# FFN activation scratch in DRAM made double-buffered, with its write semaphore split in two and the SP queue's write and read order rearranged

A Trainium2 kernel in raw Bass, reviewed for correctness before it was run.

## The reference

~~~python
import numpy as np
import jax
import jax.numpy as jnp
def _softmax(x, axis=-1):
    return jax.nn.softmax(x, axis=axis)
def _gelu(x):
    return jax.nn.gelu(x, approximate=True)
def _silu(x):
    return jax.nn.silu(x)
def _sigmoid(x):
    return jax.nn.sigmoid(x)
def _layernorm(x, axis=-1, eps=1e-05):
    m = jnp.mean(x, axis=axis, keepdims=True)
    v = jnp.var(x, axis=axis, keepdims=True)
    return (x - m) / jnp.sqrt(v + eps)
def _scatter_add(tgt, idx, src, axis=0):
    return tgt.at[idx].add(src)
def _segment_sum(src, seg, n):
    return jax.ops.segment_sum(src, seg, n)
kernel_name = 'mk_hybrid_d1_jaxref_r8_db9910'
def setup_inputs(seed: int=0):
    np.random.seed(seed)
    _w = jnp.asarray
    def _L0_attn_a_setup():
        import jax, jax.numpy as jnp
        import numpy as np
        D_MODEL = 256
        NUM_HEADS = 16
        DK = D_MODEL // NUM_HEADS
        key = jax.random.key(seed)
        kx, kq, kk, kv, ko = jax.random.split(key, 5)
        s = 1.0 / np.sqrt(D_MODEL)
        return {'x': jax.random.normal(kx, (4, 256, D_MODEL), dtype=jnp.float32), 'Wq': jax.random.normal(kq, (D_MODEL, D_MODEL), dtype=jnp.float32) * s, 'Wk': jax.random.normal(kk, (D_MODEL, D_MODEL), dtype=jnp.float32) * s, 'Wv': jax.random.normal(kv, (D_MODEL, D_MODEL), dtype=jnp.float32) * s, 'Wo': jax.random.normal(ko, (D_MODEL, D_MODEL), dtype=jnp.float32) * s}
    _L0_attn_a_in = _L0_attn_a_setup()
    def _L0_attn_b_setup():
        import jax, jax.numpy as jnp
        import numpy as np
        B, L, H, NH = (2, 256, 256, 16)
        K = H // NH
        EPS = 1e-05
        SCALE = K ** (-0.5)
        def _gla(q, k, v, g):
            def step(S, xs):
                q_t, k_t, v_t, g_t = xs
                S = jnp.exp(g_t)[:, :, None] * S + k_t[:, :, None] * v_t[:, None, :]
                o_t = jnp.einsum('bk,bkv->bv', q_t, S)
                return (S, o_t)
            S0 = jnp.zeros((q.shape[0], q.shape[2], v.shape[2]), dtype=q.dtype)
            xs = (jnp.swapaxes(q, 0, 1), jnp.swapaxes(k, 0, 1), jnp.swapaxes(v, 0, 1), jnp.swapaxes(g, 0, 1))
            _, o = jax.lax.scan(step, S0, xs)
            return jnp.swapaxes(o, 0, 1)
        key = jax.random.key(seed)
        k0, k1, k2, k3, k4 = jax.random.split(key, 5)
        std = 0.02
        return {'hidden_states': jax.random.normal(k0, (B, L, H), dtype=jnp.float32), 'Wq': jax.random.normal(k1, (K, H), dtype=jnp.float32) * std, 'Wk': jax.random.normal(k2, (K, H), dtype=jnp.float32) * std, 'Wog': jax.random.normal(k3, (H, H), dtype=jnp.float32) * std, 'Wig': jax.random.normal(k4, (H, H), dtype=jnp.float32) * std, 'g_weight': jnp.ones((H,), dtype=jnp.float32)}
    _L0_attn_b_in = _L0_attn_b_setup()
    def _L0_ffn_setup():
        import jax, jax.numpy as jnp
        import numpy as np
        HIDDEN = 256
        INTER = 1024
        COMPRESSION = 128.9
        def _n_ctrl(out_size, in_size):
            return max(16, int(out_size * in_size / COMPRESSION))
        def _catmull_rom_grid(n_ctrl, n_samples):
            t = np.linspace(0.0, n_ctrl - 1.0, n_samples, dtype=np.float64)
            i = np.clip(np.floor(t).astype(np.int64), 0, n_ctrl - 2)
            f = (t - i).astype(np.float32)
            idx = np.stack([np.clip(i + k, 0, n_ctrl - 1) for k in (-1, 0, 1, 2)], axis=0)
            return (jnp.asarray(idx.astype(np.int32)), jnp.asarray(f))
        def spline_reconstruct(control_points, out_size, in_size):
            n = out_size * in_size
            idx, f = _catmull_rom_grid(control_points.shape[0], n)
            p0, p1, p2, p3 = (control_points[idx[0]], control_points[idx[1]], control_points[idx[2]], control_points[idx[3]])
            f2 = f * f
            f3 = f2 * f
            w = 0.5 * (2.0 * p1 + (p2 - p0) * f + (2.0 * p0 - 5.0 * p1 + 4.0 * p2 - p3) * f2 + (3.0 * p1 - p0 - 3.0 * p2 + p3) * f3)
            return w.reshape(out_size, in_size)
        key = jax.random.key(seed)
        k0, k1, k2, k3 = jax.random.split(key, 4)
        hidden_states = jax.random.normal(k0, (4, 256, HIDDEN), dtype=jnp.float32)
        gate_cp = jax.random.normal(k1, (_n_ctrl(INTER, HIDDEN),), dtype=jnp.float32) * 0.02
        up_cp = jax.random.normal(k2, (_n_ctrl(INTER, HIDDEN),), dtype=jnp.float32) * 0.02
        down_cp = jax.random.normal(k3, (_n_ctrl(HIDDEN, INTER),), dtype=jnp.float32) * 0.02
        return {'hidden_states': hidden_states, 'gate_cp': gate_cp, 'up_cp': up_cp, 'down_cp': down_cp}
    _L0_ffn_in = _L0_ffn_setup()
    _d = {'L0_attn_a_x': _L0_attn_a_in['x'], 'L0_attn_a_Wq': _L0_attn_a_in['Wq'], 'L0_attn_a_Wk': _L0_attn_a_in['Wk'], 'L0_attn_a_Wv': _L0_attn_a_in['Wv'], 'L0_attn_a_Wo': _L0_attn_a_in['Wo'], 'L0_attn_b_Wq': _L0_attn_b_in['Wq'], 'L0_attn_b_Wk': _L0_attn_b_in['Wk'], 'L0_attn_b_Wog': _L0_attn_b_in['Wog'], 'L0_attn_b_Wig': _L0_attn_b_in['Wig'], 'L0_attn_b_g_weight': _L0_attn_b_in['g_weight'], 'L0_ffn_gate_cp': _L0_ffn_in['gate_cp'], 'L0_ffn_up_cp': _L0_ffn_in['up_cp'], 'L0_ffn_down_cp': _L0_ffn_in['down_cp']}
    _x0 = _d['L0_attn_a_x']
    _d['L0_attn_a_x'] = jax.random.normal(jax.random.fold_in(jax.random.key(seed), 1), (16, 256, 256), dtype=_x0.dtype)
    del _x0
    return _d
def reference(L0_attn_a_x, L0_attn_a_Wq, L0_attn_a_Wk, L0_attn_a_Wv, L0_attn_a_Wo, L0_attn_b_Wq, L0_attn_b_Wk, L0_attn_b_Wog, L0_attn_b_Wig, L0_attn_b_g_weight, L0_ffn_gate_cp, L0_ffn_up_cp, L0_ffn_down_cp):
    def _L0_attn_a_ref(x, Wq, Wk, Wv, Wo):
        import jax, jax.numpy as jnp
        import numpy as np
        D_MODEL = 256
        NUM_HEADS = 16
        DK = D_MODEL // NUM_HEADS
        B, S, D = x.shape
        H, dk = (NUM_HEADS, DK)
        q = (x @ Wq.T).reshape(B, S, H, dk).transpose(0, 2, 1, 3)
        k = (x @ Wk.T).reshape(B, S, H, dk).transpose(0, 2, 1, 3)
        v = (x @ Wv.T).reshape(B, S, H, dk).transpose(0, 2, 1, 3)
        scores = jnp.einsum('bhqd,bhkd->bhqk', q, k) / jnp.sqrt(jnp.float32(dk))
        causal = jnp.tril(jnp.ones((S, S), dtype=bool))
        scores = jnp.where(causal, scores, jnp.finfo(scores.dtype).min)
        probs = jax.nn.softmax(scores, axis=-1)
        attn = jnp.einsum('bhqk,bhkd->bhqd', probs, v)
        attn = attn.transpose(0, 2, 1, 3).reshape(B, S, D)
        return attn @ Wo.T
    def _L0_attn_b_ref(hidden_states, Wq, Wk, Wog, Wig, g_weight):
        import jax, jax.numpy as jnp
        import numpy as np
        B, L, H, NH = (2, 256, 256, 16)
        K = H // NH
        EPS = 1e-05
        SCALE = K ** (-0.5)
        def _gla(q, k, v, g):
            def step(S, xs):
                q_t, k_t, v_t, g_t = xs
                S = jnp.exp(g_t)[:, :, None] * S + k_t[:, :, None] * v_t[:, None, :]
                o_t = jnp.einsum('bk,bkv->bv', q_t, S)
                return (S, o_t)
            S0 = jnp.zeros((q.shape[0], q.shape[2], v.shape[2]), dtype=q.dtype)
            xs = (jnp.swapaxes(q, 0, 1), jnp.swapaxes(k, 0, 1), jnp.swapaxes(v, 0, 1), jnp.swapaxes(g, 0, 1))
            _, o = jax.lax.scan(step, S0, xs)
            return jnp.swapaxes(o, 0, 1)
        x = hidden_states
        q = x @ Wq.T
        k_sig = jax.nn.sigmoid(x @ Wk.T)
        q = jax.nn.silu(q) * SCALE
        gf = jax.nn.log_sigmoid(-k_sig)
        o = _gla(q, k_sig, x, gf)
        go = o @ Wog.T + x @ Wig.T
        rms = o * jax.lax.rsqrt(jnp.mean(o * o, axis=-1, keepdims=True) + EPS) * g_weight
        return rms * go * jax.nn.sigmoid(go)
    def _L0_ffn_ref(hidden_states, gate_cp, up_cp, down_cp):
        import jax, jax.numpy as jnp
        import numpy as np
        HIDDEN = 256
        INTER = 1024
        COMPRESSION = 128.9
        def _n_ctrl(out_size, in_size):
            return max(16, int(out_size * in_size / COMPRESSION))
        def _catmull_rom_grid(n_ctrl, n_samples):
            t = np.linspace(0.0, n_ctrl - 1.0, n_samples, dtype=np.float64)
            i = np.clip(np.floor(t).astype(np.int64), 0, n_ctrl - 2)
            f = (t - i).astype(np.float32)
            idx = np.stack([np.clip(i + k, 0, n_ctrl - 1) for k in (-1, 0, 1, 2)], axis=0)
            return (jnp.asarray(idx.astype(np.int32)), jnp.asarray(f))
        def spline_reconstruct(control_points, out_size, in_size):
            n = out_size * in_size
            idx, f = _catmull_rom_grid(control_points.shape[0], n)
            p0, p1, p2, p3 = (control_points[idx[0]], control_points[idx[1]], control_points[idx[2]], control_points[idx[3]])
            f2 = f * f
            f3 = f2 * f
            w = 0.5 * (2.0 * p1 + (p2 - p0) * f + (2.0 * p0 - 5.0 * p1 + 4.0 * p2 - p3) * f2 + (3.0 * p1 - p0 - 3.0 * p2 + p3) * f3)
            return w.reshape(out_size, in_size)
        gate_w = spline_reconstruct(gate_cp, INTER, HIDDEN)
        up_w = spline_reconstruct(up_cp, INTER, HIDDEN)
        down_w = spline_reconstruct(down_cp, HIDDEN, INTER)
        gate = jnp.einsum('bsh,ih->bsi', hidden_states, gate_w)
        up = jnp.einsum('bsh,ih->bsi', hidden_states, up_w)
        inter = jax.nn.silu(gate) * up
        return jnp.einsum('bsi,hi->bsh', inter, down_w)
    x = L0_attn_a_x
    x = x + _L0_attn_a_ref(_layernorm(x, axis=-1), L0_attn_a_Wq, L0_attn_a_Wk, L0_attn_a_Wv, L0_attn_a_Wo)
    x = x + _L0_ffn_ref(_layernorm(x, axis=-1), L0_ffn_gate_cp, L0_ffn_up_cp, L0_ffn_down_cp)
    x = x + _L0_attn_b_ref(_layernorm(x, axis=-1), L0_attn_b_Wq, L0_attn_b_Wk, L0_attn_b_Wog, L0_attn_b_Wig, L0_attn_b_g_weight)
    x = x + _L0_ffn_ref(_layernorm(x, axis=-1), L0_ffn_gate_cp, L0_ffn_up_cp, L0_ffn_down_cp)
    return x
_drawn_inputs = setup_inputs
def setup_inputs(seed=0):
    import zlib
    import numpy as np
    out = dict(_drawn_inputs(seed))
    spreads = {'L0_attn_b_g_weight': (1.0, 0.2)}
    factors = {'L0_attn_b_Wog': 2.934}
    for name, (base, spread) in spreads.items():
        noise = np.random.default_rng([zlib.crc32(name.encode()), seed]).standard_normal(out[name].shape)
        drawn = base * np.exp(spread * noise) if base else spread * noise
        out[name] = jnp.asarray(drawn.astype(out[name].dtype))
    for name, factor in factors.items():
        out[name] = (out[name] * factor).astype(out[name].dtype)
    return out
~~~

## The kernel before

This version passed the check below.

Parts that the change does not touch are left out, as marked.

~~~python
from contextlib import ExitStack
import numpy as np
import concourse.bass as bass
from concourse import mybir
ACT = mybir.ActivationFunctionType
ALU = mybir.AluOpType
AX = mybir.AxisListType
F32 = mybir.dt.float32
F32R = mybir.dt.float32r
BF16 = mybir.dt.bfloat16
P = 128
B = 16
S = 256
D = 256
NT = B * S // P
TB = S // P
CT = D // P
H = 16
DK = D // H
HH = 8
NP = H // 2
EPS = 1e-5
NEG = -3.0e38
INTER = 1024
MT = INTER // P
N_CTRL = 2033
WIN = 6
FRONT = 2
BACK = 3
N_CP = FRONT + N_CTRL + BACK
NF = 42
NFX = 3 * NF
NB = 14
FSTEP = P + 1
FROWS = 3 * FSTEP
KG = 16
GROUPS = (0, 16, 32, 64, 96)
CROSS = 48
NEAR = (64, 96)
GR = 112
AM = 3 * P
GROW = 2.0 ** 60
BIG = 3.0e38
LEAD = 2
LAG = 4
WDN = D + 4
HALF = 64
K_S = 3 * DK
K_ST = K_S + 2
PR = HH // 2
# ... lines 51 to 54 left out
def spline_features():
# ... lines 56 to 64 left out
    ]
    rows = np.arange(n) // D
    base = 127 * (rows // 64) + 2 * (rows % 64) - FRONT
    phi = np.zeros((n, WIN))
    for k in range(4):
        m = np.clip(i + k - 1, 0, N_CTRL - 1) - base
        assert m.min() >= 0 and m.max() < WIN
        np.add.at(phi, (np.arange(n), m), coef[k])
    phi = phi.reshape(INTER, D, WIN)
    feat = np.zeros((MT, NF, D + 1))
    psi = np.zeros((P, MT, NF, WIN))
    for m in range(MT):
        a = KG * m
        for s in range(NB):
            feat[m, s, a + 2 + s] = 1.0
            feat[m, NB + s, a + KG * MT + 3 + s] = 1.0
        pieces, single = ((0, a + 2), (a + 17, a + 131), (a + 146, D)), (a + 16, a + 145)
        if m == MT - 1:
            pieces, single = ((0, 114), (130, 243)), (128, 129)
        at = 2 * NB
        for lo, hi in pieces:
            v = np.polynomial.legendre.legvander((2 * np.arange(lo, hi) - (lo + hi - 1)) / (hi - lo),
# ... lines 87 to 96 left out
    feat = feat[:, :, :D]
    moments = np.zeros((MT, KG, D))
    moments[:, 0:NB] = feat[:, 2 * NB:]
    moments = moments.reshape(MT * KG, CT, P).transpose(2, 1, 0)
    return (psi.reshape(P, MT * NF * WIN).astype(np.float32),
            np.ascontiguousarray(feat.transpose(1, 0, 2).reshape(NF, MT * D).astype(np.float32)),
            np.ascontiguousarray(moments.astype(np.float32)))
def decay_starts():
    w = np.zeros((GR, 2, S), np.float32)
    for g, ref in ((0, 64), (1, 192), (2, 128)):
        r = slice(KG * g, KG * g + KG)
# ... lines 108 to 112 left out
def build(nc, x, a_wq, a_wk, a_wv, a_wo, b_wq, b_wk, b_wog, b_wig, g_weight, cpw_in, psi_in, feat_in, mom_in,
          starts, out):
    outer = ExitStack()
    with outer:
        def sb(name, shape, dt, where=outer):
            return where.enter_context(nc.sbuf_tensor(name, shape, dt))
        sems = {}
        def sem(name):
            sems[name] = outer.enter_context(nc.semaphore(name))
            return sems[name]
        bank = [outer.enter_context(nc.psum_tensor(f"bank{n}", [P, 512], F32)) for n in range(4)]
        pair_a = outer.enter_context(nc.psum_tensor("pair_a", [P, 2, 512], F32))
        pair_b = outer.enter_context(nc.psum_tensor("pair_b", [P, 2, 512], F32))
        bank_t, bank_p, bank_o, bank_y = bank
        prep_bank = bank + [pair_a[:, 0], pair_a[:, 1], pair_b[:, 0], pair_b[:, 1]]
        fill_bank = prep_bank[2:] + prep_bank[0:2]
        X = sb("X", [P, NT, D], F32)
        ident = sb("ident", [P, P], F32)
        ident16 = sb("ident16", [P, P], BF16)
        causal_neg = sb("causal_neg", [P, 2, 2, P], BF16)
        half_neg = sb("half_neg", [P, 2 * TB], F32)
        wog = sb("wog_hi", [P, CT, D], F32R), sb("wog_lo", [P, CT, D], F32R)
        wig = sb("wig_hi", [P, CT, D], F32R), sb("wig_lo", [P, CT, D], F32R)
        wqk_hi = sb("wqk_hi", [P, 2, CT, GR], F32R)
        wqk_lo = sb("wqk_lo", [P, 2, CT, GR], F32R)
        st = sb("st", [P, 2, TB, 6], F32)
        mv = sb("mv", [P, 2, TB, 2], F32)
        ve = sb("ve", [P, 2, TB], F32)
        rs = sb("rs", [P, 2, TB], F32)
        negm = sb("negm", [P, 2, TB], F32)
        nmr = sb("nmr", [P, 2, TB], F32)
        quarter = sb("quarter", [P, 1], F32)
        cst = sb("cst", [NFX, 2, MT, P], F32R)
        wd_hi = sb("wd_hi", [P, MT, D], F32R)
        wd_lo = sb("wd_lo", [P, MT, D], F32R)
        mom = sb("mom", [P, CT, MT * KG], F32)
        mom_hi = sb("mom_hi", [P, CT, MT * KG], F32R)
        mom_lo = sb("mom_lo", [P, CT, MT * KG], F32R)
        zeros = sb("zeros", [48, 32], F32)
        fst = sb("fst", [P, 2 * TB, 6], F32)
        fmv = sb("fmv", [P, 2 * TB, 2], F32)
        fve = sb("fve", [P, 2 * TB], F32)
        frs = sb("frs", [P, 2 * TB], F32)
        fnegm = sb("fnegm", [P, 2 * TB], F32)
        fnmr = sb("fnmr", [P, 2 * TB], F32)
        spline = sb("spline", [P, 3 * MT, D], F32)
        wnat = spline[:, 0:6 * CT, :].rearrange("p (w o) c -> p w o c", w=6)
        bnat = spline[0:KG, 6 * CT:6 * CT + 2, :]
        flat = spline[:, :, :].rearrange("p r c -> p (r c)")
        prod = flat[:, 0:MT * NF * WIN].rearrange("p (m f w) -> p m f w", m=MT, f=NF)
        feat = spline[0:NF, 0:MT, :]
        cdT = spline[0:NF, MT:MT + MT // 2, :].rearrange("p r (m k) -> p (r m) k", m=2)
        psi = flat[:, 14 * D:14 * D + MT * NF * WIN].rearrange("p (m f w) -> p m f w", m=MT, f=NF)
        wdn = flat[:, 14 * D:14 * D + 8 * WDN].rearrange("p (q h d) -> p q h d", q=4, h=CT)
        with ExitStack() as at:
            stack = sb("stack", [P, 2, 2, PR, 2, S], F32R, at)
            wq, wk, wv = ((sb(n + "_hi", [P, CT, D], F32R, at), sb(n + "_lo", [P, CT, D], F32R, at))
                          for n in ("wq", "wk", "wv"))
            xn = sb("xn", [P, TB, D], F32, at)
            xT_hi = sb("xT_hi", [P, 2, CT, S], F32R, at)
            xT_lo = sb("xT_lo", [P, 2, CT, S], F32R, at)
            stage = sb("stage", [P, 2, 4, S], F32R, at)
            wo = sb("wo_hi", [P, CT, D], F32R, at), sb("wo_lo", [P, CT, D], F32R, at)
            cpw = sb("cpw", [P, 3, MT, WIN], F32, at)
            cx = sb("cx", [P, 2, MT, 3, NF], F32R, at)
            cd = sb("cd", [P, MT, NF], F32, at)
            V = sb("V", [P, 2, TB, H, 32], F32, at)
            mx = sb("mx", [P, 2, 2, PR, 3], F32, at)
            mx2 = sb("mx2", [P, 2, TB, HH], F32, at)
            mrow = sb("mrow", [HH, 2, 2, S], F32R, at)
# ... lines 183 to 188 left out
        with ExitStack() as ft:
            stk = sb("stk", [P, 2, MT, 2 * S], F32R, ft)
            xr = sb("xr", [P, 2 * TB, D], F32, ft)
            fs = sb("fs", [P, 2, 3, 2 * S], F32R, ft)
            gact = sb("gact", [P, 2, 2 * S], F32, ft)
            inter = sb("inter", [P, 2, 2 * S], F32, ft)
            in_hi = sb("in_hi", [P, LAG, 2 * S], F32R, ft)
            in_lo = sb("in_lo", [P, LAG, 2 * S], F32R, ft)
            causal01 = sb("causal01", [P, AM], F32, ft)
            gw_row = sb("gw_row", [P, D], F32, ft)
            win = sb("win", [GR, 2, S], F32, ft)
            val = sb("val", [P, 2, TB, 2 * D], F32, ft)
            gT_hi = sb("gT_hi", [P, 2, CT, S], F32R, ft)
            gT_lo = sb("gT_lo", [P, 2, CT, S], F32R, ft)
            junk = sb("junk", [P, D], F32, ft)
            ssq = sb("ssq", [P, TB], F32, ft)
            vs = sb("vs", [P, TB], F32, ft)
            rr = sb("rr", [P, TB], F32, ft)
        row = iter(range(3 * MT))
        def gwork(n, parts=P):
            r = next(row)
            for _ in range(n - 1):
                next(row)
            return spline[0:parts, r:r + n, :]
        gx0, gx1, am, rms, gact_o = (gwork(2) for _ in range(5))
        gx = (gx0, gx1)
        qk = gwork(2, GR)
        am = am.rearrange("p t k -> p (t k)")[:, 0:AM]
        qs, ks, dec = (gwork(2, GR) for _ in range(3))
        kt, dt, fq, fk = (gwork(1, GR)[:, 0] for _ in range(4))
        wdx = nc.dram_tensor("wdx", [INTER + 1, D], F32, kind="Internal").ap()
        fx = nc.dram_tensor("fx", [3 * FROWS + P, 2 * S], F32, kind="Internal").ap()
        s_x = [sem(f"x_loaded{n}") for n in range(4)]
        s_w = sem("weights_loaded")
        s_cp, s_feat, s_mom = sem("control_points_loaded"), sem("features_loaded"), sem("moment_table_loaded")
        s_zero, s_zeros = sem("zeros_made"), sem("zeros_stored")
        s_momh, s_moml = sem("moment_table_high"), sem("moment_table_low")
        s_c, s_ch = sem("factors_made"), sem("factors_high")
        s_ct, s_ce = sem("factors_turned"), sem("factors_stored")
        s_wdn, s_wdx, s_wd = sem("down_rows_made"), sem("down_rows_stored"), sem("down_rows_loaded")
        s_wdh, s_wdl = sem("down_high"), sem("down_low")
        s_ident = sem("ident_made")
        s_const = sem("constants_made")
        s_stack = sem("stack_rows_set")
        s_prep_ps, s_prep_hi, s_prep_lo = sem("prep_turned"), sem("prep_high"), sem("prep_low")
        s_gc, s_gload = sem("gla_constants_made"), sem("gla_constants_loaded")
        per = {}
        def counted(name, n):
            s = sem(name)
            per[s.name] = n
            return s
        a_bn, a_mv, a_ve = counted("a_bn", 2), counted("a_mv", 2), counted("a_ve", 1)
        a_xn = counted("a_xn", 2)
        a_xl = counted("a_xl", 1)
        a_qkl = counted("a_qkl", 2)
        a_mx = counted("a_mx", NP)
        a_m = counted("a_m", 4)
        a_mh, a_ml = counted("a_mh", 2), counted("a_ml", 2)
        a_rd, a_at = counted("a_rd", 2), counted("a_at", 2)
        a_atl = counted("a_atl", 1)
        a_res = counted("a_res", 1)
        by_dve = [a_bn, a_mv, a_ve, a_xn, a_xl, a_qkl, a_mx, a_m, a_mh, a_ml, a_rd, a_at, a_atl, a_res]
        a_rs, a_pm = counted("a_rs", 1), counted("a_pm", NP)
        by_pool = [a_rs, a_pm]
        a_xh, a_qkh = counted("a_xh", 1), counted("a_qkh", 2)
        a_v, a_e = counted("a_v", 1), counted("a_e", NP)
        a_o, a_ath = counted("a_o", 2), counted("a_ath", 1)
        by_act = [a_xh, a_qkh, a_v, a_e, a_o, a_ath]
        a_xT, a_qkp, a_vp = counted("a_xT", 1), counted("a_qkp", 2), counted("a_vp", 1)
        a_sp, a_mT, a_stp = counted("a_sp", NP), counted("a_mT", 2), counted("a_stp", NP)
        a_pv, a_ot, a_atT, a_y = counted("a_pv", NP), counted("a_ot", 2), counted("a_atT", 1), counted("a_y", 1)
        by_pe = [a_xT, a_qkp, a_vp, a_sp, a_mT, a_stp, a_pv, a_ot, a_atT, a_y]
        N_STACK = 6
        a_stk = [counted(f"a_stk{h}", 16 * N_STACK) for h in range(2)]
        a_md = [counted(f"a_md{h}", 64) for h in range(2)]
        passed_dve, passed_pool = sem("passed_dve"), sem("passed_pool")
        passed_act, passed_sp = sem("passed_act"), sem("passed_sp")
        s_out = sem("out_stored")
        def ffn_semaphores():
            f = Signals()
            def own(n, count):
                return counted(f"f_{n}", count)
            f.bn, f.mv, f.nm, f.ve = own("bn", 4), own("mv", 4), own("nm", 1), own("ve", 1)
            f.xl, f.ml = own("xl", CT), own("ml", 1)
            f.up, f.il, f.res = own("up", MT), own("il", MT), own("res", 2)
            f.dve = [f.bn, f.mv, f.nm, f.ve, f.xl, f.ml, f.up, f.il, f.res]
            f.rs, f.mr = own("rs", 1), own("mr", 1)
            f.pool = [f.rs, f.mr]
            f.xn, f.xh, f.mh = own("xn", 4), own("xh", CT), own("mh", 1)
            f.si, f.ih = own("si", MT), own("ih", MT)
            f.act = [f.xn, f.xh, f.mh, f.si, f.ih]
            f.xT, f.mp = own("xT", CT), own("mp", 1)
            f.gp, f.upp, f.dp = own("gp", MT), own("upp", MT), own("dp", MT + 1)
            f.pe = [f.xT, f.mp, f.gp, f.upp, f.dp]
            f.fw, f.ld = own("fw", 96), own("ld", 16 * MT)
            f.sp = [f.fw, f.ld]
            return f
        f_ = ffn_semaphores()
        def gla_semaphores():
            f = Signals()
            def own(n, count=1):
                return counted(f"g_{n}", count)
            f.bn, f.mv, f.nm, f.ve, f.xl = own("bn", 2), own("mv", 2), own("nm"), own("ve"), own("xl")
            f.sf, f.rc, f.sb, f.qd, f.kd = own("sf"), own("rc"), own("sb"), own("qd"), own("kd")
            f.am, f.vs = own("am"), own("vs")
            f.dve = [f.bn, f.mv, f.nm, f.ve, f.xl, f.sf, f.rc, f.sb, f.qd, f.kd, f.am, f.vs]
            f.rs, f.mr = own("rs"), own("mr")
            f.rr, f.mu, f.res = own("rr"), own("mu", 2), own("res")
            f.pool = [f.rs, f.mr, f.rr, f.mu, f.res]
            f.xn, f.xh, f.gh, f.qs, f.kt, f.ks = own("xn", 2), own("xh"), own("gh"), own("qs"), own("kt"), own("ks")
            f.dt, f.de = own("dt"), own("de")
            f.wh, f.sq, f.rm, f.gs = own("wh"), own("sq", 2), own("rm", 2), own("gs")
            f.act = [f.xn, f.xh, f.gh, f.qs, f.kt, f.ks, f.dt, f.de, f.wh, f.sq, f.rm, f.gs]
            f.xT, f.qk, f.xw, f.ap, f.gi, f.o = own("xT"), own("qk"), own("xw"), own("ap"), own("gi"), own("o", 2)
            f.pe = [f.xT, f.qk, f.xw, f.ap, f.gi, f.o]
            return f
        g_ = gla_semaphores()
        def lead(eng, owned):
            for s in owned:
                eng.sem_inc(s, LEAD * per[s.name])
        def upto(s, b, k):
            return per[s.name] * (b + LEAD) + k
        def mm3(pe, dst, l_hi, l_lo, r_hi, r_lo, first, last):
            pe.matmul(dst, l_hi, r_hi, start=first, stop=False)
            pe.matmul(dst, l_hi, r_lo, start=False, stop=False)
            return pe.matmul(dst, l_lo, r_hi, start=False, stop=last)
        x_t = x.rearrange("b (t p) c -> p (b t) c", p=P)
# ... lines 316 to 327 left out
        PAIRS = B // 2
# ... lines 329 to 355 left out
        def _(sp):
# ... lines 357 to 367 left out
            def stack_half(b, u, h, after_use=True):
# ... lines 369 to 374 left out
                for a in range(2):
                    src = slice(HALF * a, HALF * a + HALF)
                    for r in range(3):
                        rows = slice(HALF * a + DK * r, HALF * a + DK * r + DK)
                        slots = slice(2 * r, 2 * r + 2) if r < 2 else slice(0, 4, 3)
                        sp.dma_start(stack[rows, u, h].bitcast(F32),
                                     stage[src, h, slots, :].bitcast(F32)).then_inc(a_stk[h], 16)
            def max_rows(b, u, h):
# ... lines 383 to 391 left out
                        sp.wait_ge(s_stack, 2 * b + 2)
                    if b and h:
                        max_rows(0, 0, 0)
                    stack_half(b, b, h, False)
            sp.wait_ge(s_c, 12)
            sp.dma_start(feat.rearrange("p r c -> p (r c)"), feat_in).then_inc(s_feat, 16)
            def store_down():
                sp.wait_ge(s_wdn, 5)
                sp.dma_start(wdx[0:INTER].rearrange("(n p) d -> p n d", p=P),
                             wdn[:, :, :, 0:D].rearrange("p q h d -> p (q h) d")).then_inc(s_wdx, 16)
                sp.dma_start(wdx[INTER:INTER + 1], wdn[0:1, 0, 0, 0:D]).then_inc(s_wdx, 16)
            def load_down(groups):
                sp.wait_ge(s_wdx, 32)
                for k in groups:
                    sp.dma_start(wd_lo[8 * k:8 * k + 8, :, :].bitcast(F32),
                                 wdx[64 * k + 1:64 * k + 65].rearrange("(m j) d -> j m d", j=8)).then_inc(s_wd, 16)
            def period(b, j, u, prev=True, nxt=True, nxt2=True, nxt3=True):
                if not isinstance(b, int) or b < B - 4:
                    ahead = bass.ds(TB * (b + 4), TB)
                    sp.dma_start(X[:, ahead, :], x_t[:, ahead, :]).then_inc(s_x[3], 16)
                max_rows(b, u, 1)
                if nxt2:
                    stack_half(b + 2, u, 0)
                if nxt:
                    max_rows(b + 1, 1 - u, 0)
                if nxt2:
                    stack_half(b + 2, u, 1)
                if isinstance(b, int) and b == 1:
                    store_down()
                if nxt and not nxt2:
                    load_down(range(KG))
            copies = fx[0:3 * FROWS, :].rearrange("(v q) t -> v q t", q=FROWS)
            def ffn(base, store):
                def write(slot, at, n):
                    sp.dma_start(copies[0:2, at:at + n, :].rearrange("v p t -> p v t"),
                                 fs[0:n, :, slot, :].bitcast(F32)).then_inc(f_.fw, 16)
                    sp.dma_start(copies[2, at:at + n, :], fs[0:n, 0, slot, :].bitcast(F32)).then_inc(f_.fw, 16)
                def write_x(g):
                    sp.wait_ge(f_.xl, upto(f_.xl, base + g, CT))
                    sp.wait_ge(f_.ld, upto(f_.ld, base + g - 1, 16 * MT))
                    for c in range(CT):
                        write(c, P * c, P)
                def write_moments(g):
                    sp.wait_ge(f_.ml, upto(f_.ml, base + g, 1))
                    write(CT, 2 + 2 * FSTEP, P - 2)
                def read(g, u):
                    sp.wait_ge(f_.fw, upto(f_.fw, base + g, 96))
                    sp.wait_ge(f_.upp, upto(f_.upp, base + g - 2, MT))
                    for m in range(MT):
                        at = 2 + KG * m
                        rows = fx[at:at + 9 * FSTEP, :].rearrange("(r q) t -> r q t", q=FSTEP)[:, 0:NB, :]
                        sp.dma_start(stk[0:NFX, u, m, :].bitcast(F32), rows).then_inc(f_.ld, 16)
                def period(g, u, prev=True, nxt=True, nxt2=True, nxt3=True):
                    if nxt:
                        read(g + 1, 1 - u)
                    if prev:
                        store(g - 1)
                    if nxt2:
                        write_x(g + 2)
                        write_moments(g + 2)
                return write_x, write_moments, read, run_pairs(period)
            def store(g):
                sp.wait_ge(f_.res, upto(f_.res, g + PAIRS, 2))
                sp.dma_start(out_t[:, bass.ds(2 * TB * g, 2 * TB), :],
                             X[:, bass.ds(2 * TB * g, 2 * TB), :]).then_inc(s_out, 16)
            f1_write_x, f1_write_moments, f1_read, run_f1 = ffn(0, lambda g: None)
            f2_write_x, f2_write_moments, f2_read, run_f2 = ffn(PAIRS, store)
            run_periods(sp, period)
            sp.wait_ge(s_zero, 1)
            sp.dma_start(copies[:, D, :].rearrange("v (p k) -> v p k", k=32), zeros[:, :]).then_inc(s_zeros, 16)
            f1_write_x(0)
            f1_write_moments(0)
            sp.wait_ge(a_stp, upto(a_stp, B - 2, NP))
            sp.wait_ge(s_zeros, 16)
            f1_read(0, 0)
            f1_write_x(1)
            f1_write_moments(1)
            sp.wait_ge(a_res, upto(a_res, B - 1, 1))
            sp.dma_start(gw_row[:, :], g_weight.rearrange("(o c) -> o c", o=1).to_broadcast([P, D])
                         ).then_inc(s_gload, 16)
            sp.dma_start(win[:, :, :], starts).then_inc(s_gload, 16)
            run_f1(sp)
            f2_write_x(0)
            f2_write_moments(0)
            f2_read(0, 0)
            f2_write_x(1)
            f2_write_moments(1)
            run_f2(sp)
            for h in range(2):
                sp.wait_ge(f_.res, upto(f_.res, 2 * PAIRS - 1, h + 1))
                tok = slice(TB * (B - 2 + h), TB * (B - 1 + h))
                sp.dma_start(out_t[:, tok, :], X[:, tok, :]).then_inc(s_out, 16)
            sp.wait_ge(s_out, 16 * (PAIRS + 1))
        @block.gpsimd
        def _(pool):
            pool.memset(ident[:, :], 0.0).then_inc(s_ident, 1)
            pool.wait_ge(s_ident, 1)
            pool.affine_select(out=ident[:, :], in_=ident[:, :], compare_op=ALU.not_equal, fill=1.0, base=0,
                               pattern=[[-1, P]], channel_multiplier=1).then_inc(s_ident, 1)
            lead(pool, by_pool + f_.pool + g_.pool)
            pool.memset(causal_neg[:, :, :, :], 0.0).then_inc(s_const, 1)
            pool.memset(half_neg[:, :], -0.5).then_inc(s_const, 1)
            pool.memset(quarter[:, :], 0.25).then_inc(s_const, 1)
            pool.memset(V[:, :, :, :, DK:DK + 1], 1.0).then_inc(s_const, 1)
            pool.memset(V[:, :, :, :, DK + 1:32], 0.0).then_inc(s_const, 1)
            pool.wait_ge(s_const, 5)
            for n in range(2):
                i = pool.affine_select(out=causal_neg[:, n], in_=causal_neg[:, n], compare_op=ALU.is_ge,
                                       fill=NEG, base=HALF * n, pattern=[[-HALF, 2], [1, P]],
                                       channel_multiplier=-1)
            i.then_inc(s_const, 1)
            pool.wait_ge(s_ident, 2)
            pool.tensor_copy(ident16[:, :], ident[:, :]).then_inc(s_const, 1)
            pool.memset(zeros[:, :], 0.0).then_inc(s_zero, 1)
            def rstd(b, u):
                pool.wait_ge(a_ve, upto(a_ve, b, 1))
                pool.tensor_tensor(rs[:, u, :], ve[:, u, :], half_neg[:, 0:TB], ALU.pow).then_inc(a_rs, 1)
            def mask(b, p):
# ... lines 510 to 622 left out
        def _(pe):
# ... lines 624 to 658 left out
            def scores(b, u, p, both=False):
# ... lines 660 to 664 left out
                for t, at_col in ((1, 0), (0, S)):
                    for n in range(2):
                        rows = slice(HALF * n, HALF * n + K_S)
                        pe.matmul(dst[:, n, at_col:at_col + S], stack[rows, u, h, p % PR, 0, P * t:P * t + P],
                                  stack[rows, u, h, p % PR, 1, :], start=(t == 1), stop=False,
                                  tile_position=(HALF * n, 0))
                return dst
            def hide_future(dst):
                for half in range(2):
                    for n in range(2):
                        rows = slice(HALF * n, HALF * n + HALF)
                        blocks = dst[:, n, P:3 * P].rearrange("p (b k) -> p b k", b=2)
                        keys = ident16[rows, rows].rearrange("p (o k) -> p o k", o=1).to_broadcast([HALF, 2, HALF])
                        i = pe.matmul(blocks[:, :, HALF * half:HALF * half + HALF], causal_neg[rows, n, half, :],
                                      keys, start=False, stop=half == 1, tile_position=(HALF * n, 0))
                i.then_inc(a_sp, 1)
# ... lines 681 to 685 left out
            def shifted(b, u, p):
# ... lines 687 to 690 left out
                for t, at_col in ((1, 0), (0, S)):
                    for n in range(2):
                        rows = slice(HALF * n, HALF * n + K_ST)
                        i = pe.matmul(pair_a[:, n, at_col:at_col + S], stack[rows, u, h, p % PR, 1, P * t:P * t + P],
                                      stack[rows, u, h, p % PR, 0, :], start=True, stop=True,
                                      tile_position=(HALF * n, 0))
                i.then_inc(a_stp, 1)
# ... lines 698 to 863 left out
            def ffn(base, tail, first):
# ... lines 865 to 870 left out
                def moments(g, dst):
                    pe.wait_ge(s_moml, 1)
                    pe.wait_ge(f_.xl, upto(f_.xl, base + g, CT))
                    for c in range(CT):
                        i = mm3(pe, dst[:, :], mom_hi[:, c, :], mom_lo[:, c, :], fs[:, 0, c, :], fs[:, 1, c, :],
                                c == 0, c == CT - 1)
                    i.then_inc(f_.mp, 1)
# ... lines 878 to 889 left out
                def period(g, u, prev=True, nxt=True, nxt2=True, nxt3=True):
                    for m in range(MT):
                        if m == 0:
                            pe.wait_ge(f_.ld, upto(f_.ld, base + g, 16 * MT))
                        pe.wait_ge(f_.si, upto(f_.si, base + g, m - 1))
                        pe.matmul(pair_a[:, m % 2, :], cst[:, 0, m, :], stk[0:NFX, u, m, :], start=True,
# ... lines 896 to 936 left out
            def g_products(n):
                pe.wait_ge(g_.kd, upto(g_.kd, n, 1))
                pe.wait_ge(g_.qd, upto(g_.qd, n, 1))
                pe.wait_ge(g_.am, upto(g_.am, n - 1, 1))
                for at, rows, k, q in ((0, GR, 0, 0), (P, CROSS, 0, 1), (2 * P, GR, 1, 1)):
                    k, q = slice(P * k, P * k + P), slice(P * q, P * q + P)
                    i = pe.matmul(pair_a[:, 0, at:at + P], qk[0:rows, 1, k], qk[0:rows, 0, q], start=True, stop=True)
                i.then_inc(g_.ap, 1)
            def g_values(n, u):
                pe.wait_ge(g_.xl, upto(g_.xl, n, 1))
                pe.wait_ge(g_.wh, upto(g_.wh, n - 1, 1))
                for t in range(TB):
                    for c in range(CT):
                        tok = slice(P * t, P * t + P)
                        i = mm3(pe, pair_a[:, 1, D * t:D * t + D], gT_hi[:, u, c, tok], gT_lo[:, u, c, tok],
                                wog[0][:, c, :], wog[1][:, c, :], c == 0, c == CT - 1)
                i.then_inc(g_.xw, 1)
            def g_gate_in(n, u):
                pe.wait_ge(g_.rm, upto(g_.rm, n - 2, 2))
# ... lines 956 to 1042 left out
        def _(act):
# ... lines 1044 to 1112 left out
            def high_down(n):
                act.wait_ge(s_wd, 256)
                rows = slice(2 * n, 2 * n + 2)
                act.activation(wd_hi[:, rows, :], wd_lo[:, rows, :].bitcast(F32), ACT.Copy).then_inc(s_wdh, 1)
            act.wait_ge(s_const, 5)
            for b in range(2):
# ... lines 1119 to 1148 left out
                        if p == 3:
                            f1_high_moments(0, pair_b[:, 0, :])
                        if p in (2, 4, 6, 7):
                            high_down((p - 1) // 2)
                    if p == 0:
                        if prev:
                            copy_o(b - 1, 1)
                    if p == 2 and nxt2:
                        copy_xT(b + 2, u)
                    if p == 3:
                        if nxt2:
                            copy_qk(b + 2, 0)
                        if prev:
                            copy_att(b - 1)
                    if p == 4:
                        copy_o(b, 0)
                        if nxt:
                            copy_v(b + 1, 1 - u)
                    if p == 5 and nxt2:
                        copy_qk(b + 2, 1)
            attention = period
            def ffn(base, tail, first):
                def normalise4(g):
                    act.wait_ge(f_.mr, upto(f_.mr, base + g, 1))
                    act.wait_ge(f_.xT, upto(f_.xT, base + g - 1, CT))
                    act.sem_inc(passed_act, 1)
                    for t in range(2 * TB):
                        act.activation(xr[:, t, :], X[:, bass.ds(2 * TB * g + t, 1), :], ACT.Identity,
                                       bias=fnmr[:, t:t + 1], scale=frs[:, t:t + 1]).then_inc(f_.xn, 1)
                def high_x(g, c, src):
                    act.wait_ge(f_.xT, upto(f_.xT, base + g, c + 1))
                    act.wait_ge(f_.fw, upto(f_.fw, base + g - 1, 96))
                    act.activation(fs[:, 0, c, :], src[:, :], ACT.Copy).then_inc(f_.xh, 1)
                def high_moments(g, src):
                    act.wait_ge(f_.mp, upto(f_.mp, base + g, 1))
                    act.activation(fs[:, 0, CT, :], src[:, :], ACT.Copy).then_inc(f_.mh, 1)
                def silu(g, m):
                    act.wait_ge(f_.gp, upto(f_.gp, base + g, m + 1))
                    act.wait_ge(f_.up, upto(f_.up, base + g, m - 1))
                    act.activation(gact[:, m % 2, :], pair_a[:, m % 2, :], ACT.Silu).then_inc(f_.si, 1)
                def high_inner(g, m):
                    act.wait_ge(f_.up, upto(f_.up, base + g, m + 1))
                    if m < LAG:
                        act.wait_ge(f_.dp, upto(f_.dp, base + g - 1, m + 1 + MT - LAG + (m == LAG - 1)))
                    else:
                        act.wait_ge(f_.dp, upto(f_.dp, base + g, m + 1 - LAG))
                    act.activation(in_hi[:, m % LAG, :], inter[:, m % 2, :], ACT.Copy).then_inc(f_.ih, 1)
                def period(g, u, prev=True, nxt=True, nxt2=True, nxt3=True):
                    for m in range(MT):
                        if not prev:
                            first(m)
                        if m or prev:
                            high_inner(g if m else g - 1, (m - 1) % MT)
                        silu(g, m)
                        if m == 0 and not prev:
                            high_moments(1, bank_t)
                            normalise4(2)
                        if m == (2 if prev else 5) and nxt2:
                            high_moments(g + 2, bank_t)
                        if m == 5 and nxt3:
                            normalise4(g + 3)
                        if (m == 2 and not prev) or (m == 7 and nxt3):
                            n = g + 3 if m == 7 else 2
                            high_x(n, 0, bank_t)
                            high_x(n, 1, bank_p)
                        if not nxt:
                            tail(m)
# ... lines 1216 to 1249 left out
            def g_decays(n, u):
                act.wait_ge(g_.dt, upto(g_.dt, n, 1))
                for rows, cut in (((0, 32), P), ((32, CROSS), 0), ((NEAR[0], GR), 64)):
                    to, of = dec[rows[0]:rows[1], u], dt[rows[0]:rows[1]]
                    if cut:
                        to, of = (v.rearrange("p (w s) -> p w s", s=cut)[:, :, 1:] for v in (to, of))
                    i = act.activation(to, of, ACT.Copy, bias=0.5, scale=-0.5)
                i.then_inc(g_.de, 1)
            def g_high_values(n, u):
                act.wait_ge(g_.xw, upto(g_.xw, n, 1))
                act.wait_ge(g_.o, upto(g_.o, n - 2, 2))
                act.activation(val[:, u, :, D:2 * D], pair_a[:, 1, :].rearrange("p (t c) -> p t c", t=TB),
# ... lines 1262 to 1345 left out
        def _(dve):
            for u in range(2):
                for a in range(2):
                    rows = slice(HALF * a + 2 * DK, HALF * a + HALF)
                    dve.memset(stack[rows, u, :, :, 1].bitcast(F32), 1.0).then_inc(s_stack, 1)
            lead(dve, by_dve + f_.dve + g_.dve)
            def stats(b, u):
# ... lines 1353 to 1517 left out
            def low_down(n):
                dve.wait_ge(s_wdh, n + 1)
                rows = slice(2 * n, 2 * n + 2)
                dve.tensor_tensor(wd_lo[:, rows, :], wd_lo[:, rows, :].bitcast(F32), wd_hi[:, rows, :].bitcast(F32),
                                  ALU.subtract).then_inc(s_wdl, 1)
            def ffn(base, tail, first, late):
# ... lines 1524 to 1539 left out
                def low_x(g, c, src):
                    dve.wait_ge(f_.xh, upto(f_.xh, base + g, c + 1))
                    dve.tensor_tensor(fs[:, 1, c, :], src[:, :], fs[:, 0, c, :].bitcast(F32),
                                      ALU.subtract).then_inc(f_.xl, 1)
                def low_moments(g, src):
                    dve.wait_ge(f_.mh, upto(f_.mh, base + g, 1))
                    dve.tensor_tensor(fs[:, 1, CT, :], src[:, :], fs[:, 0, CT, :].bitcast(F32),
                                      ALU.subtract).then_inc(f_.ml, 1)
                def gated(g, m):
# ... lines 1549 to 1615 left out
            def g_decayed(n, u):
# ... lines 1617 to 1622 left out
                dve.wait_ge(g_.qs, upto(g_.qs, n, 1))
                dve.wait_ge(g_.ap, upto(g_.ap, n - 1, 1))
                dve.tensor_tensor(qk[:, 0], qs[:, u], fq, ALU.mult).then_inc(g_.qd, 1)
                dve.wait_ge(g_.sb, upto(g_.sb, n, 1))
# ... lines 1627 to 1629 left out
            def g_masked(n):
                dve.wait_ge(g_.ap, upto(g_.ap, n, 1))
                dve.wait_ge(g_.o, upto(g_.o, n - 1, 2))
                dve.scalar_tensor_tensor(out=am, in0=pair_a[:, 0, 0:AM], scalar=BIG, in1=causal01[:, :], op0=ALU.min,
# ... lines 1634 to 1701 left out
def kernel(**inputs):
# ... lines 1703 to 1705 left out
    for name, value in inputs.items():
        if not name.endswith("_cp"):
# ... lines 1708 to 1710 left out
            arrays[name.replace("L0_", "in_")] = np.ascontiguousarray(value)
    cps = np.zeros((3, N_CP), np.float32)
    for n, name in enumerate(("gate", "up", "down")):
        cps[n, FRONT:FRONT + N_CTRL] = inputs[f"L0_ffn_{name}_cp"]
    rows = np.stack([spline_rows(m) % INTER for m in range(MT)], axis=1)
    first = 127 * (rows // 64) + 2 * (rows % 64)
    points = cps[:, first[:, :, None] + np.arange(WIN)]
    arrays["control_points"] = np.ascontiguousarray(points.transpose(1, 0, 2, 3).reshape(P, 3 * MT * WIN))
# ... lines 1719 to 1721 left out
    args = [nc.dram_tensor(n, a.shape, mybir.dt.from_np(a.dtype), kind="ExternalInput").ap()
            for n, a in arrays.items()]
    result = nc.dram_tensor("result", (B, S, D), F32, kind="ExternalOutput").ap()
# ... lines 1725 to 1727 left out
~~~

## The change

The FFN phases bounce their split activations through the DRAM scratch `fx` so that the shifted windows can be loaded into `stk`. The change gives `fx` one copy per group parity, so group g+2 can be written while group g+1 is still being read. It splits the write semaphore `fw` into `xw` for activations and `mw` for moments. ACT may then refill the activation slots of `fs` as soon as their own stores have landed, and SP issues the activation stores before the next group's loads.

~~~diff
--- before.py
+++ after.py
@@ -147,9 +147,9 @@
         wd_lo = sb("wd_lo", [P, MT, D], F32R)
         mom = sb("mom", [P, CT, MT * KG], F32)
         mom_hi = sb("mom_hi", [P, CT, MT * KG], F32R)
         mom_lo = sb("mom_lo", [P, CT, MT * KG], F32R)
-        zeros = sb("zeros", [48, 32], F32)
+        zeros = sb("zeros", [96, 32], F32)
         fst = sb("fst", [P, 2 * TB, 6], F32)
         fmv = sb("fmv", [P, 2 * TB, 2], F32)
         fve = sb("fve", [P, 2 * TB], F32)
         frs = sb("frs", [P, 2 * TB], F32)
@@ -216,9 +216,9 @@
         am = am.rearrange("p t k -> p (t k)")[:, 0:AM]
         qs, ks, dec = (gwork(2, GR) for _ in range(3))
         kt, dt, fq, fk = (gwork(1, GR)[:, 0] for _ in range(4))
         wdx = nc.dram_tensor("wdx", [INTER + 1, D], F32, kind="Internal").ap()
-        fx = nc.dram_tensor("fx", [3 * FROWS + P, 2 * S], F32, kind="Internal").ap()
+        fx = nc.dram_tensor("fx", [2, 3 * FROWS + P, 2 * S], F32, kind="Internal").ap()
         s_x = [sem(f"x_loaded{n}") for n in range(4)]
         s_w = sem("weights_loaded")
         s_cp, s_feat, s_mom = sem("control_points_loaded"), sem("features_loaded"), sem("moment_table_loaded")
         s_zero, s_zeros = sem("zeros_made"), sem("zeros_stored")
@@ -279,10 +279,10 @@
             f.act = [f.xn, f.xh, f.mh, f.si, f.ih]
             f.xT, f.mp = own("xT", CT), own("mp", 1)
             f.gp, f.upp, f.dp = own("gp", MT), own("upp", MT), own("dp", MT + 1)
             f.pe = [f.xT, f.mp, f.gp, f.upp, f.dp]
-            f.fw, f.ld = own("fw", 96), own("ld", 16 * MT)
-            f.sp = [f.fw, f.ld]
+            f.xw, f.mw, f.ld = own("xw", 64), own("mw", 32), own("ld", 16 * MT)
+            f.sp = [f.xw, f.mw, f.ld]
             return f
         f_ = ffn_semaphores()
         def gla_semaphores():
             f = Signals()
@@ -419,37 +419,41 @@
                 if isinstance(b, int) and b == 1:
                     store_down()
                 if nxt and not nxt2:
                     load_down(range(KG))
-            copies = fx[0:3 * FROWS, :].rearrange("(v q) t -> v q t", q=FROWS)
+            copies = fx[:, 0:3 * FROWS, :].rearrange("u (v q) t -> u v q t", q=FROWS)
             def ffn(base, store):
-                def write(slot, at, n):
-                    sp.dma_start(copies[0:2, at:at + n, :].rearrange("v p t -> p v t"),
-                                 fs[0:n, :, slot, :].bitcast(F32)).then_inc(f_.fw, 16)
-                    sp.dma_start(copies[2, at:at + n, :], fs[0:n, 0, slot, :].bitcast(F32)).then_inc(f_.fw, 16)
-                def write_x(g):
+                def write(u, slot, at, n, landed):
+                    sp.dma_start(copies[u, 0:2, at:at + n, :].rearrange("v p t -> p v t"),
+                                 fs[0:n, :, slot, :].bitcast(F32)).then_inc(landed, 16)
+                    sp.dma_start(copies[u, 2, at:at + n, :], fs[0:n, 0, slot, :].bitcast(F32)).then_inc(landed, 16)
+                def write_x(g, u):
                     sp.wait_ge(f_.xl, upto(f_.xl, base + g, CT))
-                    sp.wait_ge(f_.ld, upto(f_.ld, base + g - 1, 16 * MT))
+                    sp.wait_ge(f_.ld, upto(f_.ld, base + g - 2, 16 * MT))
                     for c in range(CT):
-                        write(c, P * c, P)
-                def write_moments(g):
+                        write(u, c, P * c, P, f_.xw)
+                def write_moments(g, u):
                     sp.wait_ge(f_.ml, upto(f_.ml, base + g, 1))
-                    write(CT, 2 + 2 * FSTEP, P - 2)
+                    write(u, CT, 2 + 2 * FSTEP, P - 2, f_.mw)
                 def read(g, u):
-                    sp.wait_ge(f_.fw, upto(f_.fw, base + g, 96))
+                    sp.wait_ge(f_.xw, upto(f_.xw, base + g, 64))
+                    sp.wait_ge(f_.mw, upto(f_.mw, base + g, 32))
                     sp.wait_ge(f_.upp, upto(f_.upp, base + g - 2, MT))
                     for m in range(MT):
                         at = 2 + KG * m
-                        rows = fx[at:at + 9 * FSTEP, :].rearrange("(r q) t -> r q t", q=FSTEP)[:, 0:NB, :]
+                        rows = fx[u, at:at + 9 * FSTEP, :].rearrange("(r q) t -> r q t", q=FSTEP)[:, 0:NB, :]
                         sp.dma_start(stk[0:NFX, u, m, :].bitcast(F32), rows).then_inc(f_.ld, 16)
                 def period(g, u, prev=True, nxt=True, nxt2=True, nxt3=True):
+                    if nxt2 and prev:
+                        write_x(g + 2, u)
                     if nxt:
                         read(g + 1, 1 - u)
                     if prev:
                         store(g - 1)
+                    if nxt2 and not prev:
+                        write_x(g + 2, u)
                     if nxt2:
-                        write_x(g + 2)
-                        write_moments(g + 2)
+                        write_moments(g + 2, u)
                 return write_x, write_moments, read, run_pairs(period)
             def store(g):
                 sp.wait_ge(f_.res, upto(f_.res, g + PAIRS, 2))
                 sp.dma_start(out_t[:, bass.ds(2 * TB * g, 2 * TB), :],
@@ -457,26 +461,28 @@
             f1_write_x, f1_write_moments, f1_read, run_f1 = ffn(0, lambda g: None)
             f2_write_x, f2_write_moments, f2_read, run_f2 = ffn(PAIRS, store)
             run_periods(sp, period)
             sp.wait_ge(s_zero, 1)
-            sp.dma_start(copies[:, D, :].rearrange("v (p k) -> v p k", k=32), zeros[:, :]).then_inc(s_zeros, 16)
-            f1_write_x(0)
-            f1_write_moments(0)
+            for u in range(2):
+                sp.dma_start(copies[u, :, D, :].rearrange("v (p k) -> v p k", k=32),
+                             zeros[48 * u:48 * u + 48, :]).then_inc(s_zeros, 16)
+            f1_write_x(0, 0)
+            f1_write_moments(0, 0)
             sp.wait_ge(a_stp, upto(a_stp, B - 2, NP))
-            sp.wait_ge(s_zeros, 16)
+            sp.wait_ge(s_zeros, 32)
             f1_read(0, 0)
-            f1_write_x(1)
-            f1_write_moments(1)
+            f1_write_x(1, 1)
             sp.wait_ge(a_res, upto(a_res, B - 1, 1))
             sp.dma_start(gw_row[:, :], g_weight.rearrange("(o c) -> o c", o=1).to_broadcast([P, D])
                          ).then_inc(s_gload, 16)
             sp.dma_start(win[:, :, :], starts).then_inc(s_gload, 16)
+            f1_write_moments(1, 1)
             run_f1(sp)
-            f2_write_x(0)
-            f2_write_moments(0)
+            f2_write_x(0, 0)
+            f2_write_moments(0, 0)
             f2_read(0, 0)
-            f2_write_x(1)
-            f2_write_moments(1)
+            f2_write_x(1, 1)
+            f2_write_moments(1, 1)
             run_f2(sp)
             for h in range(2):
                 sp.wait_ge(f_.res, upto(f_.res, 2 * PAIRS - 1, h + 1))
                 tok = slice(TB * (B - 2 + h), TB * (B - 1 + h))
@@ -1176,12 +1182,13 @@
                         act.activation(xr[:, t, :], X[:, bass.ds(2 * TB * g + t, 1), :], ACT.Identity,
                                        bias=fnmr[:, t:t + 1], scale=frs[:, t:t + 1]).then_inc(f_.xn, 1)
                 def high_x(g, c, src):
                     act.wait_ge(f_.xT, upto(f_.xT, base + g, c + 1))
-                    act.wait_ge(f_.fw, upto(f_.fw, base + g - 1, 96))
+                    act.wait_ge(f_.xw, upto(f_.xw, base + g - 1, 64))
                     act.activation(fs[:, 0, c, :], src[:, :], ACT.Copy).then_inc(f_.xh, 1)
                 def high_moments(g, src):
                     act.wait_ge(f_.mp, upto(f_.mp, base + g, 1))
+                    act.wait_ge(f_.mw, upto(f_.mw, base + g - 1, 32))
                     act.activation(fs[:, 0, CT, :], src[:, :], ACT.Copy).then_inc(f_.mh, 1)
                 def silu(g, m):
                     act.wait_ge(f_.gp, upto(f_.gp, base + g, m + 1))
                     act.wait_ge(f_.up, upto(f_.up, base + g, m - 1))
~~~

## The check

The check is the build for the chip, then a run in the instruction-level simulator with its race detector on. The run must end, and the outputs must be finite and agree with the reference within bounds. The ways it can end:

A. it passes
B. a data race: two accesses to the same memory (SBUF, PSUM or DRAM) that nothing orders, a PSUM bank conflict among them
C. a semaphore race: a wait that different increments can meet, or an increment or clear that is not ordered with a wait and can change what the wait sees
D. deadlock or hang: instructions wait on each other for ever, whether the build finds the cycle, the simulator stops, or the run times out
E. NaN or inf turns up in an output or on the way
F. wrong values: finite, but they differ from the reference by more than the check allows
G. a read of memory that was never written or still holds another tile's data, or an access out of bounds
H. the build refuses the kernel: no space, an operand or instruction that the hardware rules do not allow, or a check of the builder such as low-precision accumulation
I. the chip stops the program with an error

## The review, before the run

**Shapes and layout.** `copies[u, :, D, :]` is again 3x512 elements, and `zeros[48 * u:48 * u + 48, :]` matches it. Both zero stores are awaited with `s_zeros` at 32. The highest row read is 8*129+114+13 = 1159, inside 1289. Row 256, which r = 1 reaches, is zeroed in both copies. Safe.

**Counts.** `write_x` issues 4 DMAs, which is 64. `write_moments` issues 2, which is 32. Both semaphores are in `f.sp`, so they should receive the same lead as before. Safe.

**`fx` reuse.** `write_x(g + 2, u)` waits for `ld` of group g, the last reader of that copy. `write_moments(g + 2, u)` follows it on SP. Across phases, `f2_write_x(0, 0)` waits for group 6 and `f2_write_x(1, 1)` for group 7. Safe.

**`fs` reuse.** `high_x(g)` now waits for `xw` of g-1 in place of `fw`, and that wait no longer covers PE's moment matmuls, which read the same slots. ACT runs `high_moments(g-1)`, with its wait on `mp`, earlier in program order. The old `fw` wait would have deadlocked otherwise. The moment slot is guarded by the new `mw` wait. DVE's low halves follow `xh` and `mh`. Safe.

**`xw` and `mw` as counters.** SP issues `write_x(g + 2)` before it waits for `xw` of g+1. However, `xl` of g+2 comes after `high_x(g+2)`, which waited for all 64 of g+1. The increments of two groups never mix. `mw` is closed the same way through `ml`.

**Start of f1.** `f1_write_moments(1, 1)` now follows the `a_res` wait, and ACT's `high_moments(2)` at m == 5 needs `mw` of group 1. This is a cycle only if the last attention residual comes after that step. The last attention residual probably comes before that step, so a hang looks unlikely. The tail itself is not shown.

**`ld` as a counter: the least trusted place.** PE's only guard on `stk` is `pe.wait_ge(f_.ld, upto(f_.ld, base + g, 16 * MT))`. All eight loads of each group increment this one semaphore. The count identifies a group only if group g's loads have landed before SP issues those of g+1.

The old `write_x(g+1)` waited for `ld` of g and sat between the two reads in every period. The new wait is one group older, `base + g - 2`.

- Periods 1 to 5: `write_x(g + 2, u)` now precedes `read(g + 1, 1 - u)` and waits for `ld` of g. Closed.
- Period 0: `write_moments(1, 1)` waits for `ml` of 1. ACT produces `mh` of 1 after `silu(0, 0)`, which follows PE's wait for `ld` of 0. Closed.
- Period 6: `nxt` is true and `nxt2` is false, so no `write_x` runs. `read(7, 1)` waits for `xw` of 7, `mw` of 7 and `upp` of 5. The moments of 7 are made in ACT's period 5, and `upp` of 5 ends PE's period 5. Neither follows any wait for `ld` of 6.

So in f1, SP can issue the loads of group 7 while those of group 6 are formally in flight. PE's wait for group 6 is 128*(6+2)+128 = 1152. The lead of 256 plus groups 0 to 5 gives 1024. The last 128 may come from either group's DMAs.

The Trainium skill's page "DMA: Bandwidth & Descriptors" says DMAs from one queue need not complete in order, and that two in flight on one semaphore can satisfy a wait early. The loads of group 6 probably land a whole period earlier in simulated time, so values should stay right. A detector that works on ordering should still object. f2 has the same hole.

The main doubts are whether the detector treats one queue's DMAs as ordered, and whether the unseen PE lines delay the last `upp` past the `ld` wait.

A 33%, B 6%, C 50%, D 6%, E 1%, F 1%, G 1%, H 1%, I 1%

Forecast: C

## The result

The version failed with a semaphore race.

~~~text
SemaphoreRace: SP (I-605) increments semaphore 193:f_ld from 1152 to 1168 and is not ordered after PE (I-4429)'s wait for it >= 1152, which can be met by SP (I-591) (incremented it to 1040), SP (I-592) (incremented it to 1056), SP (I-593) (incremented it to 1072), SP (I-594) (incremented it to 1088), SP (I-595) (incremented it to 1104), SP (I-596) (incremented it to 1120), SP (I-597) (incremented it to 1136), SP (I-598) (incremented it to 1152) and also by SP (I-592) (incremented it to 1056), SP (I-593) (incremented it to 1072), SP (I-594) (incremented it to 1088), SP (I-595) (incremented it to 1104), SP (I-596) (incremented it to 1120), SP (I-597) (incremented it to 1136), SP (I-598) (incremented it to 1152) and this update: on hardware the wait may pass after either.
~~~

## The repair

A later version passed the same check. Against the failing version:

~~~diff
--- before.py
+++ after.py
@@ -431,19 +431,19 @@
                     sp.wait_ge(f_.ld, upto(f_.ld, base + g - 2, 16 * MT))
                     for c in range(CT):
                         write(u, c, P * c, P, f_.xw)
                 def write_moments(g, u):
                     sp.wait_ge(f_.ml, upto(f_.ml, base + g, 1))
                     write(u, CT, 2 + 2 * FSTEP, P - 2, f_.mw)
                 def read(g, u):
                     sp.wait_ge(f_.xw, upto(f_.xw, base + g, 64))
                     sp.wait_ge(f_.mw, upto(f_.mw, base + g, 32))
-                    sp.wait_ge(f_.upp, upto(f_.upp, base + g - 2, MT))
+                    sp.wait_ge(f_.upp, upto(f_.upp, base + g - 1, 1))
                     for m in range(MT):
                         at = 2 + KG * m
                         rows = fx[u, at:at + 9 * FSTEP, :].rearrange("(r q) t -> r q t", q=FSTEP)[:, 0:NB, :]
                         sp.dma_start(stk[0:NFX, u, m, :].bitcast(F32), rows).then_inc(f_.ld, 16)
                 def period(g, u, prev=True, nxt=True, nxt2=True, nxt3=True):
                     if nxt2 and prev:
                         write_x(g + 2, u)
                     if nxt:
                         read(g + 1, 1 - u)
~~~

## Why

**The fault.** PE guards `stk` with one line, `pe.wait_ge(f_.ld, upto(f_.ld, base + g, 16 * MT))`. All the loads of every group raise the same semaphore `f_.ld`, eight per group and 16 each. The count names a group only if PE has passed its wait, or all of that group's loads have landed, before SP issues the next group's loads.

**The numbers.** `f_.ld` rises by 128 per group, and `LEAD` adds 256 at the start. Group 6 of the first FFN therefore takes it from 1024 to 1152, and PE's wait for that group is 128 * (6 + 2) + 128 = 1152. In the message, I-591 to I-598 raise it to 1040 through 1152, so they are the eight loads of group 6. I-605 raises it from 1152 to 1168, so it is the first load of group 7.

**What lies between them.** Six SP instructions separate I-598 from I-605. By the code these are the `ml` wait and two stores of `write_moments(7, 1)` in period 5, then the three waits of `read(7, 1)` in period 6. No `write_x` fits in that gap, which agrees with `nxt2` being false in period 6.

To the detector, none of those four waits shows that group 6's increments of `f_.ld` have landed. They are `ml` of 7, `xw` of 7, `mw` of 7 and `upp` of 5. So, to the detector, I-605's 16 may be counted while one of group 6's loads, such as I-591, is still short. That is the second set in the message: I-592 to I-598 and "this update".

**Why the old version passed.** There `write_x(g + 2)` came after `read(g + 1)` and waited for `ld` of group g+1. In period 5 it waited for group 6 before period 6 issued group 7. The change made that wait one group older (`base + g - 2`) and, where `prev` is true, moved the call ahead of the read.

In periods 1 to 5 the moved call still closes the gap, because it waits for `ld` of g just before `read(g + 1)`. In period 0 the `ml` wait of `f1_write_moments(1, 1)` closes it, since ACT makes those moments after `silu(0, 0)`. Period 6 has no `write_x`, so no wait of that kind remains.

**The repair.** The only changed line is in `read`: `sp.wait_ge(f_.upp, upto(f_.upp, base + g - 1, 1))`. For `read(7, 1)` SP now waits for the first up product of group 6. PE's wait for `ld` of group 6 stands at `m == 0`, ahead of that group's matmuls on `stk`, so PE has passed the wait before SP issues I-605's load. This is a real ordering from the consumer back to the producer, so it cures the fault.

The line keeps the old protection of `stk`. With eight increments per group, group g-1 plus 1 is one more than all of group g-2. It also leaves the first read free to start: `read(0, 0)` in the first FFN asks for 9, and the lead already gives 16.

The two copies of `fx`, the two zero stores, the split into `xw` and `mw`, and the store order all stay unchanged from the failing version in the later version that passed. None of them is faulty under this check.

**Not settled.** By the same code, period 6 of the second FFN has the same gap (group 14 against 15). The message names only the first FFN, and repairing one without the other was not run. The line that increments `upp` is among the lines left out. Restoring an SP wait for `ld` of the preceding group inside `read` should also order it; not run.

## On a chip

It is likely harmless here: the `mw` stores of 7 stand behind group 6's loads on the SP queue, and SP waits for them before it issues group 7's loads. The Trainium skill's page "DMA: Bandwidth & Descriptors" reports stale reads on trn2 when two DMAs in flight share one semaphore, but it also says that a DMA's increment lands only after every earlier write from that SDMA engine. Going by the waits, group 6's loads should also have about a period of work to land in; no chip run is shown.

## The review in hindsight

The review was right and named the exact place. The deciding step was asking, for each period, which SP wait lies between `read(g)` and `read(g + 1)` and follows the landing of group g. It closed periods 1 to 5 with the moved `write_x` and period 0 with the `ml` wait, then found that in period 6 "`nxt` is true and `nxt2` is false, so no `write_x` runs". The threshold it computed, 1152, is the one in the message.

It also separated the ordering fault from the likely timing, so it did not slide to wrong values. Its worry about a hang at the start of the first FFN was not borne out: the repaired version keeps that order and passed.

## What to carry to other kernels

When every round of DMAs raises one semaphore and a consumer waits for each round's count, check on each trip that the next round cannot be issued until the consumer has passed its wait or the earlier round has fully landed. When a change weakens or moves a wait, list what else that wait was ordering, including semaphores it was not written for. Walk the last trips separately, because a conditional call that carries the ordering may be absent there. Check whether an acknowledgement that the consumer sends after its wait, or a wait for the earlier round, stands at the issue of the next round itself, so that no trip issues without it.
